# A change to a kernel

A Trainium2 kernel in Tile for eight cores. Each change is traced through the code before it is run; then its result is given, and at the end why.

## The inputs

From the reference program:

~~~python
kernel_name = 'mk_decoder_postln_d1_seqx_r8_6c7853'
~~~

The reference program's inputs, by name, type and shape, before any split over the cores:

~~~text
x: bfloat16 [32, 64, 256]
ctx_512: bfloat16 [32, 64, 64]
L0_attn_Wq: bfloat16 [256, 256]
L0_attn_bq: bfloat16 [256]
L0_attn_Wk: bfloat16 [256, 256]
L0_attn_bk: bfloat16 [256]
L0_attn_Wv: bfloat16 [256, 256]
L0_attn_bv: bfloat16 [256]
L0_attn_Wo: bfloat16 [256, 256]
L0_attn_bo: bfloat16 [256]
L0_attn_alibi_slopes: bfloat16 [16]
L0_ffn_gate_w: bfloat16 [64, 256]
L0_ffn_w_gate_up: bfloat16 [64, 352, 256]
L0_ffn_w_down: bfloat16 [64, 256, 176]
L0_ffn_ws_gate_up: bfloat16 [704, 256]
L0_ffn_ws_down: bfloat16 [256, 352]
~~~

## The kernel

This version passes the check below.

~~~python
import numpy as np
import concourse.bass as bass
from concourse import mybir
from concourse.kernels.custom_comms import mesh
BF = mybir.dt.bfloat16
F16 = mybir.dt.float16
F32 = mybir.dt.float32
ALU = mybir.AluOpType
AF = mybir.ActivationFunctionType
AX = mybir.AxisListType
C = 64
NEG = -30000.0
def input_shard_spec():
    ax = ("core_a", "core_b", "hbm")
    return {
        "x": (ax, None, None),
        "ctx_512": (ax, None, None),
        "L0_ffn_w_gate_up": (ax, None, None),
        "L0_ffn_w_down": (ax, None, None),
    }
def bc(ap, axis, n):
    u = ap.unsqueeze(axis)
    shape = list(u.shape)
    shape[axis] = n
    return u.broadcast_to(shape)
def np_bf16(a):
    import ml_dtypes
    return np.asarray(a, dtype=np.float32).astype(ml_dtypes.bfloat16)
def kernel(tc, ins, outs):
    nc = tc.nc
    G = [list(range(8))]
    V, S, PL, PE = nc.vector, nc.scalar, nc.gpsimd, nc.tensor
    p = np.arange(128)
    ident_np = np.eye(128)
    tri_np = (p[:, None] < p[None, :]).astype(np.float32)
    causal_np = np.where((p[:, None] % 64) >= np.arange(64)[None, :], 0.0, NEG).astype(np.float16)
    kmask_np = (p[:, None] // 8 % 4 == np.arange(4)[None, :]).astype(np.float32)
    words = np.concatenate([
        np_bf16(ident_np).view(np.uint16), np_bf16(tri_np).view(np.uint16),
        causal_np.view(np.uint16), kmask_np.view(np.uint16).reshape(128, 8)], 1)
    import ml_dtypes
    ctab = nc.inline_tensor(np.ascontiguousarray(words).view(ml_dtypes.bfloat16), name="ctab")
    aug = np.zeros((3, 2, 4, 4, 32), np.float32)
    aug[2, 0, :, :, 17] = 1.0
    aug[1, 1, :, :, 16] = 1.0
    pos = np.tile(np.arange(64), 4)
    posr_np = np.stack([np.ones(256), pos, -pos])
    rtab = nc.inline_tensor(np_bf16(np.concatenate([aug.reshape(3, 1024), posr_np], 1)), name="rtab")
    sel_np = (np.arange(64)[:, None, None] % 32 == np.arange(8)[None, :, None]) * np.ones((64, 8, 64))
    stab = nc.inline_tensor(np_bf16(sel_np.reshape(64, 512)), name="stab")
    with tc.sbuf_pool(name="sb", bufs=1) as sb, tc.sbuf_pool(name="wk", bufs=2) as wk, \
            tc.psum_pool(name="ps", bufs=6) as ps, tc.psum_pool(name="pa", bufs=1) as pa:
        def T(shape, dt, name, tag=None):
            return sb.tile(shape, dt, name=name, tag=tag or name)
        def PS(shape, dt, name):
            return ps.tile(shape, dt, name=name, tag="ps")
        def zero(eng, ap):
            eng.memset(ap, 0.0)
        xflat = ins["x"][:].rearrange("b s d -> (b s) d")
        dum = T([128, 8], F32, "dum")
        augt = T([128, 2, 4, 128], BF, "augt")
        posr = T([128, 256], BF, "posr")
        WqP = T([128, 2, 2, 512], BF, "WqP", tag="QT")
        V.memset(augt[:].rearrange("p a g c -> p (a g c)").bitcast(F32), 0.0)
        V.memset(posr[:].bitcast(F32), 0.0)
        V.memset(dum[:], 0.0)
        S.activation(dum[:, 0:1], dum[:, 1:2], AF.Tanh)
        x_tm = T([128, 2, 256], BF, "x_tm")
        nc.scalar.dma_start(out=x_tm[:], in_=xflat.rearrange("(t p) d -> p t d", p=128))
        WT = {n: T([128, 2, 256], BF, n + "T") for n in ("Wq", "Wk", "Wv", "Wo")}
        for n in ("Wq", "Wk", "Wv", "Wo"):
            nc.sync.dma_start_transpose(out=WT[n][:], in_=ins["L0_attn_" + n][:, :])
        ct = T([128, 328], BF, "ct")
        nc.scalar.dma_start(out=ct[:], in_=ctab[:, :])
        ident, tri = ct[:, 0:128], ct[:, 128:256]
        cmt = ct[:, 256:320].bitcast(F16)
        cft = ct[:, 320:328].bitcast(F32)
        nc.scalar.dma_start(out=augt[0:3].rearrange("p a g c -> p (a g c)"), in_=rtab[:, 0:1024])
        nc.scalar.dma_start(out=posr[0:3], in_=rtab[:, 1024:1280])
        bia = T([1, 5, 256], BF, "bia")
        for i, n in enumerate(("bq", "bk", "bv", "bo")):
            PL.dma_start(out=bia[:, i, :], in_=ins["L0_attn_" + n][:].rearrange("(o c) -> o c", o=1))
        PL.dma_start(out=bia[:, 4, 0:16], in_=ins["L0_attn_alibi_slopes"][:].rearrange("(o h) -> o h", o=1))
        ctx_dup = T([128, 4, 64], BF, "ctx_dup")
        cb2 = ins["ctx_512"][:].rearrange("b s d -> s b d")
        PL.dma_start(out=ctx_dup[0:64], in_=cb2)
        PL.dma_start(out=ctx_dup[64:128], in_=cb2)
        sel = T([64, 8, 64], BF, "sel")
        PL.dma_start(out=sel[:], in_=stab[:, :].rearrange("p (h k) -> p h k", h=8))
        gT = T([128, 2, 64], BF, "gT")
        nc.sync.dma_start_transpose(out=gT[:], in_=ins["L0_ffn_gate_w"][:, :])
        wsT = T([128, 2, 704], BF, "wsT")
        nc.sync.dma_start_transpose(out=wsT[:], in_=ins["L0_ffn_ws_gate_up"][:, :])
        wgT = T([128, 2, 2816], BF, "wgT")
        nc.sync.dma_start_transpose(out=wgT[:], in_=ins["L0_ffn_w_gate_up"][:].rearrange("e f h -> (e f) h"))
        wd_flat = ins["L0_ffn_w_down"][:].rearrange("e h f -> (e h f)")
        wd_rows = ins["L0_ffn_w_down"][:].rearrange("e h f -> (e h) f")
        wsd = T([128, 3, 256], BF, "wsd")
        for m, c0 in enumerate((0, 128, 224)):
            nc.sync.dma_start_transpose(out=wsd[:, m:m + 1, :], in_=ins["L0_ffn_ws_down"][:, c0:c0 + 128])
        wd1 = T([128, 1, 2048], BF, "wd1")
        nc.sync.dma_start_transpose(out=wd1[:], in_=wd_rows[:, 0:128])
        wd2e = T([128, 1, 1792], BF, "wd2e")
        nc.sync.dma_start_transpose(
            out=wd2e[:], in_=wd_flat[112:112 + 1792 * 176].rearrange("(r f) -> r f", f=176)[:, 0:128])
        wd2o = T([128, 1, 2048], BF, "wd2o")
        nc.sync.dma_start_transpose(out=wd2o[:], in_=wd_rows[:, 48:176])
        engs = mybir.EngineType
        with tc.manual_schedule(engines={engs.PE, engs.Activation, engs.DVE, engs.Pool}):
            zero(V, WqP[:].rearrange("p w k c -> p (w k c)").bitcast(F32))
            V_bd = T([128, 4, 8, 34], BF, "V_bd")
            zero(PL, V_bd[:].rearrange("p b m c -> p (b m c)").bitcast(F32))
            bvt = T([128, 2, 256], BF, "bvt")
            zero(PL, bvt[:].rearrange("p a c -> p (a c)").bitcast(F32))
            ctx_bd = T([128, 4, 8, 18], BF, "ctx_bd")
            zero(PL, ctx_bd[:].rearrange("p b m c -> p (b m c)").bitcast(F32))
            for tl, c in ((V_bd, 32), (ctx_bd, 16)):
                PL.memset(tl[0:64, :, :, c:c + 1], 1.0)
                PL.memset(tl[64:128, :, :, c + 1:c + 2], 1.0)
            mhalf = T([128, 2], F32, "mhalf")
            PL.memset(mhalf[:], -0.5)
            onesm = T([128, 128], BF, "onesm")
            PL.memset(onesm[:], 1.0)
            lg = T([128, 2, 66], F32, "lg")
            SENT = -3.0e38
            PL.memset(lg[:, :, 64:66], SENT)
            a16 = lambda i: augt[0:1, i].rearrange("p g (i c) -> p i g c", i=4)
            qkT = [T([128, 4, 256], BF, f"qkT{w}") for w in range(2)]
            xT = T([128, 2, 256], BF, "xT")
            xTp = PS([128, 2, 256], BF, "xTp")
            for t in range(2):
                for kt in range(2):
                    PE.transpose(xTp[:, kt, t * 128:(t + 1) * 128], x_tm[:, t, kt * 128:(kt + 1) * 128], ident)
            V.tensor_copy(xT[:], xTp[:])
            for w, n in enumerate(("Wq", "Wk")):
                for kt in range(2):
                    V.tensor_copy(
                        WqP[:, w, kt, :].rearrange("p (g i c) -> p g i c", g=4, i=4)[:, :, :, 0:16],
                        WT[n][:, kt, :].rearrange("p (i g c) -> p g i c", i=4, g=4))
                V.tensor_copy(a16(w)[:, :, :, 0:16], bia[:, w, :].rearrange("p (i g c) -> p i g c", i=4, g=4))
                V.tensor_copy(a16(w)[:, :, :, 16 + w], bia[:, 4, 0:16].rearrange("p (i g) -> p i g", i=4))
            V.tensor_copy(bvt[0:1], bia[:, 2:4, :])
            for w, n in enumerate(("Wq", "Wk")):
                for half in range(2):
                    pq = PS([128, 2, 256], F32, "pq")
                    for gg in range(2):
                        g = half * 2 + gg
                        for kt in range(2):
                            PE.matmul(pq[:, gg, :], lhsT=WqP[:, w, kt, g * 128:(g + 1) * 128], rhs=xT[:, kt, :],
                                      start=(kt == 0), stop=False)
                        PE.matmul(pq[:, gg, :], lhsT=augt[:, w, g, :], rhs=posr[:, :], start=False, stop=True)
                    if half == 0:
                        V.tensor_copy(qkT[w][:, 0:2, :], pq[:])
                    else:
                        S.copy(qkT[w][:, 2:4, :], pq[:])
            qT, kT = qkT
            Sb = [PS([128, 2, 4, 64], F32, f"S{i}") for i in range(4)]
            th = T([128, 2, 16, 64], F16, "th", tag="A0")
            for t in range(2):
                for g in range(4):
                    for bb in range(2):
                        b = 2 * t + bb
                        for i in range(4):
                            PE.matmul(Sb[i][bb * 64:bb * 64 + 64, t, g, :],
                                      lhsT=qT[32 * i:32 * i + 18, g, b * 64:(b + 1) * 64],
                                      rhs=kT[32 * i:32 * i + 18, g, b * 64:(b + 1) * 64],
                                      start=True, stop=True, skip_group_check=True)
                for i in range(4):
                    S.activation(th[:, t, 4 * i:4 * i + 4, :], Sb[i][:, t], AF.Tanh, scale=1.0 / 120.0)
            ctx_rep = T([128, 2, 8, 4, 8], BF, "ctx_rep")
            for t in range(2):
                for bb in range(2):
                    PL.tensor_copy(ctx_rep[bb * 64:bb * 64 + 64, t],
                                   bc(ctx_dup[bb * 64:bb * 64 + 64, 2 * t + bb, :].rearrange("p (g d) -> p g d", g=8), 2, 4))
            PL.tensor_copy(ctx_bd[0:64, :, :, 0:8], ctx_dup[0:64].rearrange("p b (g d) -> p b g d", g=8))
            PL.tensor_copy(ctx_bd[64:128, :, :, 8:16], ctx_dup[64:128].rearrange("p b (g d) -> p b g d", g=8))
            pv = PS([128, 4, 128], F32, "pv")
            for b in range(4):
                for h2 in range(2):
                    for kt in range(2):
                        PE.matmul(pv[h2 * 64:h2 * 64 + 64, b, :], lhsT=xT[:, kt, b * 64:(b + 1) * 64],
                                  rhs=WT["Wv"][:, kt, :].rearrange("p (m h c) -> p m h c", m=8, h=2)[:, :, h2, :],
                                  start=(kt == 0), stop=False, skip_group_check=True)
                    PE.matmul(pv[h2 * 64:h2 * 64 + 64, b, :], lhsT=posr[:, 0:64],
                              rhs=bvt[:, 0, :].rearrange("p (m h c) -> p m h c", m=8, h=2)[:, :, h2, :],
                              start=False, stop=True, skip_group_check=True)
            pvv = pv[:].rearrange("p b (m c) -> p b m c", m=8)
            S.copy(V_bd[0:64, :, :, 0:16], pvv[0:64])
            S.copy(V_bd[64:128, :, :, 16:32], pvv[64:128])
            pc = PS([128, 2, 2, 128], BF, "pc")
            for t in range(2):
                for hh in range(2):
                    PE.transpose(pc[:, t, hh, :], ctx_rep[:, t].rearrange("p g r d -> p (g r d)")[:, hh * 128:(hh + 1) * 128], ident)
            ctxT = T([128, 2, 2, 128], BF, "ctxT")
            S.copy(ctxT[:], pc[:])
            km = T([128, 2, 2, 4, 128], BF, "km")
            def make_km():
                for h in range(4):
                    V.tensor_scalar(km[:, :, :, h].rearrange("p t h c -> p (t h) c"),
                                    ctxT[:].rearrange("p t h c -> p (t h) c"), cft[:, h:h + 1], None, op0=ALU.mult)
            thm = T([128, 2, 16, 64], F16, "thm", tag="A1")
            mf = T([128, 2, 16, 32], F16, "mf")
            mx = T([128, 2, 16], F32, "mx")
            ths = T([128, 2, 16, 64], F16, "ths", tag="A2")
            Pm = T([128, 2, 16, 64], BF, "Pm", tag="A3")
            oTs = T([128, 2, 256], BF, "oTs")
            x1 = T([128, 2, 256], F32, "x1")
            x1b = T([128, 2, 256], BF, "x1b")
            x1T = T([128, 2, 256], BF, "x1T")
            r2 = T([128, 2, 256], F32, "r2")
            x2 = T([128, 2, 256], F32, "x2")
            x2b = T([128, 2, 256], BF, "x2b")
            x2l = T([128, 2, 256], BF, "x2l")
            x2T = T([128, 2, 256], BF, "x2T")
            t8 = T([128, 2, 8], F32, "t8")
            nm = T([128, 2], F32, "nm")
            ex = T([128, 2, 64], F32, "ex")
            Z = T([128, 2], F32, "Z")
            rep = T([128, 2, 66], F32, "rep")
            mask = T([128, 2, 64], BF, "mask")
            PL.memset(t8[:, :, :], SENT)
            iot = T([128, 2, C, 8], BF, "iot")
            PL.iota(iot[:], pattern=[[0, 2], [1, C], [0, 8]], base=1, channel_multiplier=0, allow_small_or_imprecise_dtypes=True)
            def ln_stats(r, nm_, t):
                st = T([128, 6], F32, f"{nm_}st{t}")
                mv = T([128, 2], F32, f"{nm_}mv{t}")
                ve = T([128, 1], F32, f"{nm_}ve{t}")
                rstd = T([128, 1], F32, f"{nm_}rstd{t}")
                V.bn_stats(st[:], r)
                V.bn_aggr(mv[:], st[:])
                V.tensor_scalar(ve[:], mv[:, 1:2], 1e-5, None, op0=ALU.add)
                PL.tensor_tensor(rstd[:], ve[:], mhalf[:, 0:1], op=ALU.pow)
                return mv, rstd
            def ln_apply(r, st, nm_, t, out_bf, out_f32=None):
                mv, rstd = st
                V.tensor_scalar(out_bf, r, mv[:, 0:1], rstd[:], op0=ALU.subtract, op1=ALU.mult)
                if out_f32 is not None:
                    nb = T([128, 1], F32, f"{nm_}nb{t}")
                    V.scalar_tensor_tensor(nb[:], mv[:, 0:1], -1.0, rstd[:], op0=ALU.mult, op1=ALU.mult)
                    S.activation(out_f32, r, AF.Identity, bias=nb[:], scale=rstd[:])
            nmxs = [T([128, 4, 32], BF, f"nmx{t}") for t in range(2)]
            for t in range(2):
                zero(PL, nmxs[t][:].rearrange("p i c -> p (i c)").bitcast(F32))
            def chain(t):
                V.tensor_tensor(thm[:, t], th[:, t], bc(cmt, 1, 16), op=ALU.add)
                V.tensor_tensor(mf[:, t], thm[:, t, :, 0:32], thm[:, t, :, 32:64], op=ALU.max)
                V.tensor_tensor(mf[:, t, :, 0:16], mf[:, t, :, 0:16], mf[:, t, :, 16:32], op=ALU.max)
                V.tensor_reduce(mx[:, t], mf[:, t, :, 0:16], axis=AX.X, op=ALU.max)
                V.tensor_tensor(ths[:, t], thm[:, t], bc(mx[:, t], 2, 64), op=ALU.subtract)
                S.activation(Pm[:, t], ths[:, t], AF.Exp, scale=30.0)
                yield
                pt = PS([128, 8, 128], BF, "pt")
                for m in range(8):
                    PE.transpose(pt[:, m, :], Pm[:, t, 2 * m:2 * m + 2, :].rearrange("p h k -> p (h k)"), ident)
                PT = wk.tile([128, 8, 128], BF, name="PT", tag="PT")
                V.tensor_copy(PT[:], pt[:])
                yield
                po = PS([128, 8, 34], F32, "po")
                for m in range(8):
                    for bb in range(2):
                        PE.matmul(po[bb * 64:bb * 64 + 64, m, :], lhsT=PT[:, m, bb * 64:bb * 64 + 64],
                                  rhs=V_bd[:, 2 * t + bb, m, :], start=True, stop=True, skip_group_check=True)
                rs = wk.tile([128, 8, 2], F32, name="rs", tag="rs")
                V.reciprocal(rs[:], po[:, :, 32:34])
                ob = wk.tile([128, 256], BF, name="ob", tag="ob")
                V.tensor_tensor(ob[:].rearrange("p (m h d) -> p m h d", m=8, h=2),
                                po[:, :, 0:32].rearrange("p m (h d) -> p m h d", h=2), bc(rs[:], 3, 16), op=ALU.mult)
                yield
                wo = PS([128, 256], F32, "wo")
                PE.matmul(wo[:], lhsT=ident, rhs=x_tm[:, t], start=True, stop=False)
                PE.matmul(wo[:], lhsT=posr[:, 0:128], rhs=bvt[:, 1, :], start=False, stop=False)
                pot = PS([128, 2, 128], BF, "pot")
                for kt in range(2):
                    PE.transpose(pot[:, kt, :], ob[:, kt * 128:(kt + 1) * 128], ident)
                V.tensor_copy(oTs[:, :, t * 128:(t + 1) * 128], pot[:])
                yield
                for kt in range(2):
                    PE.matmul(wo[:], lhsT=oTs[:, kt, t * 128:(t + 1) * 128], rhs=WT["Wo"][:, kt, :],
                              start=False, stop=(kt == 1))
                st = ln_stats(wo[:], "l1", t)
                yield
                ln_apply(wo[:], st, "l1", t, x1b[:, t], x1[:, t])
                x1Tp = PS([128, 2, 128], BF, "x1Tp")
                for hh in range(2):
                    PE.transpose(x1Tp[:, hh, :], x1b[:, t, hh * 128:(hh + 1) * 128], ident)
                V.tensor_copy(x1T[:, :, t * 128:(t + 1) * 128], x1Tp[:])
                yield
                nmx = nmxs[t]
                Px = T([128, 32, 64], BF, f"Px{t}", tag=f"Y{t}")
                pss = []
                for i in range(4):
                    if t == 1 and i >= 2:
                        pp = pa.tile([128, 2, 4, 64], F32, name=f"pss{t}{i}", tag=f"acc{i - 2}")
                    else:
                        pp = PS([128, 2, 4, 64], F32, "pss")
                    pss.append(pp)
                for hh in range(2):
                    for bb in range(2):
                        for i in range(4):
                            PE.matmul(pss[i][bb * 64:bb * 64 + 64, hh],
                                      lhsT=x1T[32 * i:32 * i + 32, hh, t * 128 + bb * 64:t * 128 + bb * 64 + 64],
                                      rhs=km[32 * i:32 * i + 32, t, hh, :, bb * 64:bb * 64 + 64],
                                      start=(hh == 0), stop=False, skip_group_check=True)
                PXT = T([128, 16, 128], BF, f"PXT{t}", tag=f"Y{2 + t}")
                flat = [p_[:].rearrange("p h r k -> p (h r) k") for p_ in pss]
                for hf in range(2):
                    for i in (2 * hf, 2 * hf + 1):
                        V.tensor_reduce(nmx[:, i, 0:8], flat[i], axis=AX.X, op=ALU.max, negate=True)
                    pnm = PS([64, 128], BF, "pnm")
                    PE.transpose(pnm[:], nmx[:, 2 * hf:2 * hf + 2, :].rearrange("p i c -> p (i c)"), ident)
                    yield
                    nmT = T([64, 128], BF, f"nmT{t}{hf}")
                    V.tensor_copy(nmT[:], pnm[:])
                    for i2 in range(2):
                        PE.matmul(flat[2 * hf + i2], lhsT=nmT[32 * i2:32 * i2 + 8, :], rhs=sel[32 * i2:32 * i2 + 8],
                                  start=False, stop=True, skip_group_check=True)
                    for i in (2 * hf, 2 * hf + 1):
                        S.activation(Px[:, i * 8:i * 8 + 8], flat[i], AF.Exp, scale=float(1.0 / np.sqrt(8.0)))
                yield
                for hf in range(2):
                    pt = PS([128, 8, 128], BF, "ptx")
                    for m in range(8):
                        PE.transpose(pt[:, m, :], Px[:, 16 * hf + 2 * m:16 * hf + 2 * m + 2, :].rearrange("p h k -> p (h k)"), ident)
                    if hf == 0:
                        V.tensor_copy(PXT[:, 8 * hf:8 * hf + 8], pt[:])
                    else:
                        S.copy(PXT[:, 8 * hf:8 * hf + 8], pt[:])
                    yield
                pox = PS([128, 16, 18], F32, "pox")
                for m in range(16):
                    i, hh, rp = m // 4, m // 2 % 2, m % 2
                    for bb in range(2):
                        PE.matmul(pox[bb * 64:bb * 64 + 64, hh * 8 + i * 2 + rp, :], lhsT=PXT[:, m, bb * 64:bb * 64 + 64],
                                  rhs=ctx_bd[:, 2 * t + bb, hh * 4 + i, :], start=True, stop=True, skip_group_check=True)
                rx = wk.tile([128, 16, 2], F32, name="rx", tag="rx")
                V.reciprocal(rx[:], pox[:, :, 16:18])
                xo = wk.tile([128, 256], F32, name="xo", tag="xo")
                V.tensor_tensor(xo[:].rearrange("p (m h d) -> p m h d", m=16, h=2),
                                pox[:, :, 0:16].rearrange("p m (h d) -> p m h d", h=2), bc(rx[:], 3, 8), op=ALU.mult)
                V.tensor_tensor(r2[:, t], xo[:], x1[:, t], op=ALU.add)
                st = ln_stats(r2[:, t], "l2", t)
                yield
                ln_apply(r2[:, t], st, "l2", t, x2b[:, t], x2[:, t])
                x2Tp = PS([128, 2, 128], BF, "x2Tp")
                for hh in range(2):
                    PE.transpose(x2Tp[:, hh, :], x2b[:, t, hh * 128:(hh + 1) * 128], ident)
                V.tensor_copy(x2T[:, :, t * 128:(t + 1) * 128], x2Tp[:])
                yield
                plg = PS([128, 64], F32, "plg")
                for hh in range(2):
                    PE.matmul(plg[:], lhsT=x2T[:, hh, t * 128:(t + 1) * 128], rhs=gT[:, hh, :], start=(hh == 0), stop=(hh == 1))
                V.tensor_copy(lg[:, t, 0:64], plg[:])
                t8r = T([128, 8], F32, f"t8r{t}")
                V.max(t8r[:], lg[:, t, 0:64])
                V.tensor_copy(t8[:, t, 0:6], t8r[:, 0:6])
                V.match_replace(rep[:, t, :], in_to_replace=t8[:, t, :], in_values=lg[:, t, :], imm_value=3.0e38)
                V.tensor_scalar(mask[:, t], rep[:, t, 0:64], 3.0e38, None, op0=ALU.is_equal)
                V.tensor_scalar(nm[:, t:t + 1], t8r[:, 0:1], -1.0, None, op0=ALU.mult)
                S.activation(ex[:, t, :], lg[:, t, 0:64], AF.Exp, bias=nm[:, t:t + 1], accum_out=Z[:, t:t + 1])
                yield
            pgs = {}
            def shared_up(t):
                for m, c0 in enumerate((0, 128, 224)):
                    if t == 0:
                        pgs[m] = PS([128, 2, 256], F32, "pgs")
                    for gu in range(2):
                        for hh in range(2):
                            PE.matmul(pgs[m][:, gu, t * 128:(t + 1) * 128], lhsT=wsT[:, hh, gu * 352 + c0:gu * 352 + c0 + 128],
                                      rhs=x2T[:, hh, t * 128:(t + 1) * 128], start=(hh == 0), stop=(hh == 1))
            chains = [chain(0), chain(1)]
            def step(t):
                next(chains[t], None)
            NSTEP = 14
            step(0)
            step(1)
            make_km()
            step(0)
            for k in range(2, NSTEP):
                step(0)
                if k == NSTEP - 1:
                    shared_up(0)
                step(1)
                if k == 7:
                    zero(PL, wsd[0:32, 2, :].bitcast(F32))
                    for ap in (wd2e[0:16, 0, :], wd2e[64:128, 0, :], wd2o[0:64, 0, :], wd2o[64:80, 0, :]):
                        zero(PL, ap.bitcast(F32))
            step(1)
            shared_up(1)
            for t in range(2):
                for _ in chains[t]:
                    raise AssertionError("chain not finished")
            S.activation(dum[:, 2:3], ex[:, 1, 0:1], AF.Silu)
            em = T([128, 2, 64], F32, "em")
            SS = T([128, 2], F32, "SS")
            den = T([128, 2], F32, "den")
            wgt = T([128, 2, 4, 2, 8], BF, "wgt")
            rank = T([128, 2, 4, 2, 8], BF, "rank")
            prk = PS([128, 2, 64], F32, "prk")
            PE.matmul(prk[:, 0, :], lhsT=tri, rhs=mask[:, 0, :], start=True, stop=True)
            PE.matmul(prk[:, 1, :], lhsT=tri, rhs=mask[:, 1, :], start=True, stop=False)
            PE.matmul(prk[:, 1, :], lhsT=onesm[:, :], rhs=mask[:, 0, :], start=False, stop=True)
            jes = lambda ap: ap.rearrange("p (s j e) -> p j e s", s=8, j=4)
            for t in range(2):
                V.scalar_tensor_tensor(rank[:, t], jes(prk[:, t]), 1.0, jes(mask[:, t]), op0=ALU.add, op1=ALU.mult)
            P = T([128, 2, 4, 2, C, 8], BF, "P")
            xsend = [T([128, 8, 2, 128], BF, f"xsend{j}", tag=f"XS{j}") for j in range(4)]
            xrecv = [T([128, 8, 2, 128], BF, f"xrecv{j}", tag=f"A{j}") for j in range(4)]
            ysend = [T([128, 8, 256], BF, f"ysend{j}", tag=f"XS{j}") for j in range(4)]
            yrecv = [T([128, 8, 256], BF, f"yrecv{j}", tag=f"Y{j}") for j in range(4)]
            sact = T([128, 3, 256], BF, "sact")
            QT = T([128, 2, 4, 8, 128], BF, "QT")
            acc = {}
            def make_p(j):
                for t in range(2):
                    V.tensor_tensor(P[:, t, j], iot[:], bc(rank[:, t, j], 2, C), op=ALU.is_equal)
            def dispatch(j):
                for hf in range(2):
                    for hh in range(2):
                        pd = PS([128, 4, 2, 64], F32, "pd")
                        for t in range(2):
                            PE.matmul(pd[:], lhsT=x2b[:, t, hh * 128:(hh + 1) * 128],
                                      rhs=P[:, t, j].rearrange("p e c s -> p s e c")[:, hf * 4:hf * 4 + 4],
                                      start=(t == 0), stop=(t == 1))
                        dst = xsend[j][:, hf * 4:hf * 4 + 4, hh, :]
                        src = pd[:].rearrange("p s e c -> p s (e c)")
                        if hh == 0 and hf == 0:
                            V.tensor_copy(dst, src)
                        else:
                            S.copy(dst, src)
                mesh.tile_mesh_alltoall_device(tc, xrecv[j][:].rearrange("p r h c -> p r (h c)"),
                                               xsend[j][:].rearrange("p r h c -> p r (h c)"),
                                               "R p S f -> S p R f", replica_groups=G, stream=f"x{j}")
            def shared_act():
                for m in range(3):
                    ssil = wk.tile([128, 256], BF, name="ssil", tag="ob")
                    S.activation(ssil[:], pgs[m][:, 0, :], AF.Silu)
                    V.tensor_tensor(sact[:, m, :], pgs[m][:, 1, :], ssil[:], op=ALU.mult)
            def shared_down():
                for t in range(2):
                    acc[t] = pa.tile([128, 256], F32, name=f"acc{t}", tag=f"acc{t}")
                    for m in range(3):
                        PE.matmul(acc[t][:], lhsT=sact[:, m, t * 128:(t + 1) * 128], rhs=wsd[:, m, :], start=(m == 0), stop=False,
                                  skip_group_check=True)
                    for r in (x2b, x2l):
                        PE.matmul(acc[t][:], lhsT=ident, rhs=r[:, t], start=False, stop=False, skip_group_check=True)
            Qs = {}
            def make_q(j):
                for t in range(2):
                    Q = wk.tile([128, 128, 8], BF, name="Q", tag="Q")
                    V.tensor_tensor(Q[:].rearrange("p (e c) s -> p e c s", e=2), P[:, t, j], bc(wgt[:, t, j], 2, C), op=ALU.mult)
                    Qs[t] = Q
            def make_qt(j):
                for t in range(2):
                    pq = PS([128, 8, 128], BF, "pqt")
                    for R in range(8):
                        PE.transpose(pq[:, R, :], Qs[t][:, :, R], ident)
                    S.copy(QT[:, t, j], pq[:])
                if j < 3:
                    make_q(j + 1)
            def combine(t, j):
                for R in range(8):
                    PE.matmul(acc[t][:], lhsT=QT[:, t, j, R, :], rhs=yrecv[j][:, R, :], start=False,
                              stop=(j == 3 and R == 7), skip_group_check=True)
            acts = {j: {} for j in range(4)}
            def glu(gu, tag):
                sg = wk.tile([128, 8, C], BF, name="sg", tag="sg")
                a = wk.tile([128, 8, C], BF, name=tag, tag=tag)
                S.activation(sg[:], gu[0][:], AF.Silu)
                V.tensor_tensor(a[:], gu[1][:], sg[:], op=ALU.mult)
                return a
            def up_rem(j):
                gu = []
                for k in range(2):
                    pg = PS([128, 8, C], F32, f"pr{k}")
                    for hh in range(2):
                        for e2 in range(2):
                            c0 = (2 * j + e2) * 352 + k * 176 + 112
                            PE.matmul(pg[e2 * 64:e2 * 64 + 64], lhsT=wgT[:, hh, c0:c0 + 64],
                                      rhs=xrecv[j][:, :, hh, e2 * 64:(e2 + 1) * 64], start=(hh == 0), stop=(hh == 1))
                    gu.append(pg)
                acts[j]["r"] = glu(gu, "a2")
            def up_main(j):
                for e2 in range(2):
                    e = 2 * j + e2
                    gu = []
                    for k in range(2):
                        pg = PS([128, 8, C], F32, f"pg{k}")
                        for hh in range(2):
                            PE.matmul(pg[:], lhsT=wgT[:, hh, e * 352 + k * 176:e * 352 + k * 176 + 128],
                                      rhs=xrecv[j][:, :, hh, e2 * 64:(e2 + 1) * 64], start=(hh == 0), stop=(hh == 1))
                        gu.append(pg)
                    acts[j][e2] = glu(gu, f"a1{e2}")
            def down(j):
                for rp in range(4):
                    py = PS([128, 2, 256], F32, "py")
                    for r2_ in range(2):
                        r = rp * 2 + r2_
                        for e2 in range(2):
                            e = 2 * j + e2
                            PE.matmul(py[e2 * 64:e2 * 64 + 64, r2_, :], lhsT=acts[j][e2][:, r, :], rhs=wd1[:, 0, e * 256:(e + 1) * 256],
                                      start=True, stop=False, skip_group_check=True)
                        for e2 in range(2):
                            e = 2 * j + e2
                            w2 = wd2e if e2 == 0 else wd2o
                            PE.matmul(py[e2 * 64:e2 * 64 + 64, r2_, :], lhsT=acts[j]["r"][:, r, :], rhs=w2[:, 0, e * 256:(e + 1) * 256],
                                      start=False, stop=True, skip_group_check=True)
                    if rp % 2 == 0:
                        V.tensor_copy(ysend[j][:, rp * 2:rp * 2 + 2, :], py[:])
                    else:
                        S.copy(ysend[j][:, rp * 2:rp * 2 + 2, :], py[:])
                mesh.tile_mesh_alltoall_device(tc, yrecv[j][:], ysend[j][:], "R p S f -> S p R f", replica_groups=G, stream=f"y{j}")
            o = outs[0][:].rearrange("b s d -> (b s) d").rearrange("(r t p) d -> t p r d", p=128, t=2)
            of = T([128, 2, 256], BF, "of")
            def finish(t):
                st = ln_stats(acc[t][:], "l3", t)
                ln_apply(acc[t][:], st, "l3", t, of[:, t])
                every = T([128, 8, 256], BF, f"every{t}")
                for p0 in (0, 64):
                    mesh.tile_mesh_allgather_device(tc, every[p0:p0 + 64], of[p0:p0 + 64, t], "R p f -> S p R f",
                                                    replica_groups=G, stream=f"o{t}{p0}")
                    (nc.sync if p0 == 0 else nc.scalar).dma_start(out=o[t][p0:p0 + 64], in_=every[p0:p0 + 64])
            make_p(0)
            for t in range(2):
                PL.tensor_tensor(x2l[:, t], x2[:, t], x2b[:, t], op=ALU.subtract)
            make_p(1)
            dispatch(0)
            make_p(2)
            dispatch(1)
            make_p(3)
            dispatch(2)
            V.tensor_tensor(em[:], ex[:], mask[:], op=ALU.mult)
            V.tensor_reduce(SS[:], em[:], axis=AX.X, op=ALU.add)
            V.scalar_tensor_tensor(den[:], Z[:], 1e-20, SS[:], op0=ALU.mult, op1=ALU.add)
            V.reciprocal(den[:], den[:])
            for t in range(2):
                V.tensor_scalar(wgt[:, t], jes(em[:, t]), den[:, t:t + 1], None, op0=ALU.mult)
            dispatch(3)
            make_q(0)
            shared_act()
            up_rem(0)
            up_main(0)
            shared_down()
            up_rem(1)
            up_main(1)
            make_qt(0)
            down(0)
            up_rem(2)
            up_main(2)
            make_qt(1)
            down(1)
            up_rem(3)
            up_main(3)
            make_qt(2)
            combine(0, 0)
            down(2)
            make_qt(3)
            down(3)
            for t, j in ((1, 0), (0, 1), (0, 2), (1, 1), (0, 3), (1, 2), (1, 3)):
                combine(t, j)
                if j == 3:
                    finish(t)
~~~

## The check

Each version is built for the chip and then run in the instruction-level simulator with its race detector on. The run must end, and the outputs must be finite and agree with the reference within bounds. A version can fail by a data race, a semaphore race, a deadlock, NaN or inf, wrong values, a read of memory that it has not written, or a refusal by the build. The simulator fills memory that was never written with NaN and refuses most reads of bytes that still belong to an earlier tile. Tile gives a tile its slot at its first write; tiles of one tag take their slots in the order in which the code first writes them, while other ready work may be reordered; a deadlock over slots is found when the kernel is built.

## Change 1, to the kernel above

~~~diff
--- before.py
+++ after.py
@@ -9,6 +9,7 @@
 AF = mybir.ActivationFunctionType
 AX = mybir.AxisListType
 C = 64
+CAP = 24
 NEG = -30000.0
 def input_shard_spec():
     ax = ("core_a", "core_b", "hbm")
@@ -35,17 +36,18 @@
     tri_np = (p[:, None] < p[None, :]).astype(np.float32)
     causal_np = np.where((p[:, None] % 64) >= np.arange(64)[None, :], 0.0, NEG).astype(np.float16)
     kmask_np = (p[:, None] // 8 % 4 == np.arange(4)[None, :]).astype(np.float32)
-    words = np.concatenate([
-        np_bf16(ident_np).view(np.uint16), np_bf16(tri_np).view(np.uint16),
-        causal_np.view(np.uint16), kmask_np.view(np.uint16).reshape(128, 8)], 1)
-    import ml_dtypes
-    ctab = nc.inline_tensor(np.ascontiguousarray(words).view(ml_dtypes.bfloat16), name="ctab")
-    aug = np.zeros((3, 2, 4, 4, 32), np.float32)
+    pos = np.tile(np.arange(64), 4)
+    posr_np = np.zeros((128, 256))
+    posr_np[0], posr_np[1], posr_np[2] = 1.0, pos, -pos
+    aug = np.zeros((128, 2, 4, 4, 32), np.float32)
     aug[2, 0, :, :, 17] = 1.0
     aug[1, 1, :, :, 16] = 1.0
-    pos = np.tile(np.arange(64), 4)
-    posr_np = np.stack([np.ones(256), pos, -pos])
-    rtab = nc.inline_tensor(np_bf16(np.concatenate([aug.reshape(3, 1024), posr_np], 1)), name="rtab")
+    import ml_dtypes
+    words = np.concatenate([
+        np_bf16(ident_np).view(np.uint16), np_bf16(tri_np).view(np.uint16), causal_np.view(np.uint16),
+        np_bf16(posr_np).view(np.uint16), kmask_np.view(np.uint16).reshape(128, 8)], 1)
+    ctab = nc.inline_tensor(np.ascontiguousarray(words).view(ml_dtypes.bfloat16), name="ctab")
+    rtab = nc.inline_tensor(np_bf16(aug.reshape(128, 1024)), name="rtab")
     sel_np = (np.arange(64)[:, None, None] % 32 == np.arange(8)[None, :, None]) * np.ones((64, 8, 64))
     stab = nc.inline_tensor(np_bf16(sel_np.reshape(64, 512)), name="stab")
     with tc.sbuf_pool(name="sb", bufs=1) as sb, tc.sbuf_pool(name="wk", bufs=2) as wk, \
@@ -59,24 +61,21 @@
         xflat = ins["x"][:].rearrange("b s d -> (b s) d")
         dum = T([128, 8], F32, "dum")
         augt = T([128, 2, 4, 128], BF, "augt")
-        posr = T([128, 256], BF, "posr")
         WqP = T([128, 2, 2, 512], BF, "WqP", tag="QT")
-        V.memset(augt[:].rearrange("p a g c -> p (a g c)").bitcast(F32), 0.0)
-        V.memset(posr[:].bitcast(F32), 0.0)
         V.memset(dum[:], 0.0)
-        S.activation(dum[:, 0:1], dum[:, 1:2], AF.Tanh)
         x_tm = T([128, 2, 256], BF, "x_tm")
         nc.scalar.dma_start(out=x_tm[:], in_=xflat.rearrange("(t p) d -> p t d", p=128))
         WT = {n: T([128, 2, 256], BF, n + "T") for n in ("Wq", "Wk", "Wv", "Wo")}
         for n in ("Wq", "Wk", "Wv", "Wo"):
             nc.sync.dma_start_transpose(out=WT[n][:], in_=ins["L0_attn_" + n][:, :])
-        ct = T([128, 328], BF, "ct")
+        ct = T([128, 584], BF, "ct")
         nc.scalar.dma_start(out=ct[:], in_=ctab[:, :])
         ident, tri = ct[:, 0:128], ct[:, 128:256]
         cmt = ct[:, 256:320].bitcast(F16)
-        cft = ct[:, 320:328].bitcast(F32)
-        nc.scalar.dma_start(out=augt[0:3].rearrange("p a g c -> p (a g c)"), in_=rtab[:, 0:1024])
-        nc.scalar.dma_start(out=posr[0:3], in_=rtab[:, 1024:1280])
+        posr = ct[:, 320:576]
+        cft = ct[:, 576:584].bitcast(F32)
+        nc.scalar.dma_start(out=augt[:].rearrange("p a g c -> p (a g c)"), in_=rtab[:, :])
+        S.activation(dum[:, 0:1], dum[:, 1:2], AF.Tanh)
         bia = T([1, 5, 256], BF, "bia")
         for i, n in enumerate(("bq", "bk", "bv", "bo")):
             PL.dma_start(out=bia[:, i, :], in_=ins["L0_attn_" + n][:].rearrange("(o c) -> o c", o=1))
@@ -148,7 +147,7 @@
                         for kt in range(2):
                             PE.matmul(pq[:, gg, :], lhsT=WqP[:, w, kt, g * 128:(g + 1) * 128], rhs=xT[:, kt, :],
                                       start=(kt == 0), stop=False)
-                        PE.matmul(pq[:, gg, :], lhsT=augt[:, w, g, :], rhs=posr[:, :], start=False, stop=True)
+                        PE.matmul(pq[:, gg, :], lhsT=augt[:, w, g, :], rhs=posr, start=False, stop=True)
                     if half == 0:
                         V.tensor_copy(qkT[w][:, 0:2, :], pq[:])
                     else:
@@ -221,6 +220,7 @@
             PL.memset(t8[:, :, :], SENT)
             iot = T([128, 2, C, 8], BF, "iot")
             PL.iota(iot[:], pattern=[[0, 2], [1, C], [0, 8]], base=1, channel_multiplier=0, allow_small_or_imprecise_dtypes=True)
+            PL.memset(iot[:, :, CAP:, :], -999.0)
             def ln_stats(r, nm_, t):
                 st = T([128, 6], F32, f"{nm_}st{t}")
                 mv = T([128, 2], F32, f"{nm_}mv{t}")
@@ -402,6 +402,14 @@
             jes = lambda ap: ap.rearrange("p (s j e) -> p j e s", s=8, j=4)
             for t in range(2):
                 V.scalar_tensor_tensor(rank[:, t], jes(prk[:, t]), 1.0, jes(mask[:, t]), op0=ALU.add, op1=ALU.mult)
+            pcn = PS([128, 64], F32, "pcn")
+            for t in range(2):
+                PE.matmul(pcn[:], lhsT=onesm[:, :], rhs=mask[:, t, :], start=(t == 0), stop=(t == 1))
+            cnt = T([1, 64], BF, "cnt")
+            S.copy(cnt[:], pcn[0:1, :])
+            cnts = T([1, 8, 64], BF, "cnts")
+            mxc = T([1, 1], F32, "mxc")
+            mxi = T([1, 1], mybir.dt.int32, "mxi")
             P = T([128, 2, 4, 2, C, 8], BF, "P")
             xsend = [T([128, 8, 2, 128], BF, f"xsend{j}", tag=f"XS{j}") for j in range(4)]
             xrecv = [T([128, 8, 2, 128], BF, f"xrecv{j}", tag=f"A{j}") for j in range(4)]
@@ -410,9 +418,9 @@
             sact = T([128, 3, 256], BF, "sact")
             QT = T([128, 2, 4, 8, 128], BF, "QT")
             acc = {}
-            def make_p(j):
+            def make_p(j, rk):
                 for t in range(2):
-                    V.tensor_tensor(P[:, t, j], iot[:], bc(rank[:, t, j], 2, C), op=ALU.is_equal)
+                    V.tensor_tensor(P[:, t, j], iot[:], bc(rk[:, t, j], 2, C), op=ALU.is_equal)
             def dispatch(j):
                 for hf in range(2):
                     for hh in range(2):
@@ -455,12 +463,10 @@
                     for R in range(8):
                         PE.transpose(pq[:, R, :], Qs[t][:, :, R], ident)
                     S.copy(QT[:, t, j], pq[:])
-                if j < 3:
-                    make_q(j + 1)
-            def combine(t, j):
+            def combine(t, j, last=False):
                 for R in range(8):
                     PE.matmul(acc[t][:], lhsT=QT[:, t, j, R, :], rhs=yrecv[j][:, R, :], start=False,
-                              stop=(j == 3 and R == 7), skip_group_check=True)
+                              stop=(last and R == 7), skip_group_check=True)
             acts = {j: {} for j in range(4)}
             def glu(gu, tag):
                 sg = wk.tile([128, 8, C], BF, name="sg", tag="sg")
@@ -511,22 +517,22 @@
                 mesh.tile_mesh_alltoall_device(tc, yrecv[j][:], ysend[j][:], "R p S f -> S p R f", replica_groups=G, stream=f"y{j}")
             o = outs[0][:].rearrange("b s d -> (b s) d").rearrange("(r t p) d -> t p r d", p=128, t=2)
             of = T([128, 2, 256], BF, "of")
+            every = [T([128, 8, 256], BF, f"every{t}") for t in range(2)]
             def finish(t):
                 st = ln_stats(acc[t][:], "l3", t)
                 ln_apply(acc[t][:], st, "l3", t, of[:, t])
-                every = T([128, 8, 256], BF, f"every{t}")
-                for p0 in (0, 64):
-                    mesh.tile_mesh_allgather_device(tc, every[p0:p0 + 64], of[p0:p0 + 64, t], "R p f -> S p R f",
+                for p0, n in (((0, 128),) if t == 0 else ((0, 64), (64, 64))):
+                    mesh.tile_mesh_allgather_device(tc, every[t][p0:p0 + n], of[p0:p0 + n, t], "R p f -> S p R f",
                                                     replica_groups=G, stream=f"o{t}{p0}")
-                    (nc.sync if p0 == 0 else nc.scalar).dma_start(out=o[t][p0:p0 + 64], in_=every[p0:p0 + 64])
-            make_p(0)
+                    (nc.sync if p0 == 0 else nc.scalar).dma_start(out=o[t][p0:p0 + n], in_=every[t][p0:p0 + n])
+            make_p(0, rank)
             for t in range(2):
                 PL.tensor_tensor(x2l[:, t], x2[:, t], x2b[:, t], op=ALU.subtract)
-            make_p(1)
+            make_p(1, rank)
             dispatch(0)
-            make_p(2)
+            make_p(2, rank)
             dispatch(1)
-            make_p(3)
+            make_p(3, rank)
             dispatch(2)
             V.tensor_tensor(em[:], ex[:], mask[:], op=ALU.mult)
             V.tensor_reduce(SS[:], em[:], axis=AX.X, op=ALU.add)
@@ -536,6 +542,7 @@
                 V.tensor_scalar(wgt[:, t], jes(em[:, t]), den[:, t:t + 1], None, op0=ALU.mult)
             dispatch(3)
             make_q(0)
+            mesh.tile_mesh_allgather_device(tc, cnts[:], cnt[:], "R p f -> S p R f", replica_groups=G, stream="n")
             shared_act()
             up_rem(0)
             up_main(0)
@@ -543,19 +550,46 @@
             up_rem(1)
             up_main(1)
             make_qt(0)
+            make_q(1)
             down(0)
             up_rem(2)
             up_main(2)
             make_qt(1)
+            make_q(2)
             down(1)
             up_rem(3)
             up_main(3)
             make_qt(2)
+            make_q(3)
+            V.tensor_reduce(mxc[:], cnts[:].rearrange("p r e -> p (r e)"), axis=AX.X, op=ALU.max)
+            V.tensor_copy(mxi[:], mxc[:])
             combine(0, 0)
             down(2)
             make_qt(3)
             down(3)
             for t, j in ((1, 0), (0, 1), (0, 2), (1, 1), (0, 3), (1, 2), (1, 3)):
-                combine(t, j)
+                combine(t, j, j == 3)
                 if j == 3:
                     finish(t)
+            load = nc.values_load(mxi[0:1, 0:1], min_val=0, max_val=256)
+            rank2 = T([128, 2, 4, 2, 8], BF, "rank2")
+            def extra(n):
+                V.tensor_scalar(rank2[:].rearrange("p t j e s -> p (t j e s)"), rank[:].rearrange("p t j e s -> p (t j e s)"),
+                                -float(CAP * n), None, op0=ALU.add)
+                for j in range(4):
+                    make_p(j, rank2)
+                    dispatch(j)
+                    make_q(j)
+                    make_qt(j)
+                    up_rem(j)
+                    up_main(j)
+                    down(j)
+                    for t in range(2):
+                        combine(t, j, j == 3)
+                for t in range(2):
+                    finish(t)
+                if (n + 1) * CAP < 256:
+                    with tc.If(load > (n + 1) * CAP):
+                        extra(n + 1)
+            with tc.If(load > CAP):
+                extra(1)
~~~

### Trace

1. The diff, in order.
 - `CAP = 24`, while `C = 64` stays.
 - Tables: `ctab` gains 256 columns of `posr_np` (584 in all); `rtab` becomes a full 128x1024.
 - `posr` becomes a view `ct[:, 320:576]` and `cft` moves to `576:584`; the memsets of `augt` and `posr` go; the Tanh warm-up moves down.
 - `iot[:, :, CAP:, :]` is set to -999.
 - `pcn` (PSUM tag `ps`), `cnt`, `cnts`, `mxc` and `mxi` are new.
 - `make_p` takes the rank tile; `make_q(j + 1)` leaves `make_qt`; `combine` takes `last`.
 - `every` is made once per t; `finish(0)` gathers 128 partitions at once.
 - An allgather on stream "n" is new, then a reduce to `mxi`, `values_load`, `rank2`, and a nested `extra(n)` under `tc.If`, which calls `make_p`, `dispatch`, `make_q`, `make_qt`, `up_rem`, `up_main`, `down`, `combine` and `finish` again.

2. Tables. Widths are 128 + 128 + 64 + 256 + 8 = 584, matching `T([128, 584], BF, "ct")`. The fp32 view at column 576 starts at byte 1152, a multiple of 4. Does any row of `augt` or `posr` lose its zero fill? `aug` is now (128, 2, 4, 4, 32) zeros with rows 1 and 2 set, and `in_=rtab[:, :]` writes all 128 partitions; `posr_np` is 128x256 with rows 0 to 2 set. Row 0 of `augt` is later overwritten by the `a16(w)` copies, ordered behind the DMA by tile dependencies. All bytes have a writer.

3. Tanh on `dum`. `V.memset(dum[:], 0.0)` still precedes `S.activation(dum[:, 0:1], dum[:, 1:2], AF.Tanh)`. Only its place in the ScalarE stream changes.

4. Slot numbers. `iota` with base 1 gives c + 1, so c = 0..23 holds 1..24 and c = 24..63 holds -999, which bf16 rounds to -1000. Can a rank equal that? First pass ranks are 0..256; `rank2` is rank - 24n with n at most 10, so it lies between -240 and 232, exact in bf16. Unselected tokens give 0 or -24n, neither in 1..24. In round 1, rank 25 becomes 1 and takes slot 0; rank 48 becomes 24 and takes slot 23. The partition of tokens is right.

5. Count. `pcn` is the ones-matmul of both masks, so each row is the count per expert, at most 256, exact in bf16. `cnt` copies row 0 of PSUM through ScalarE, which may read PSUM. The gather fills `cnts[1, 8, 64]`; its max goes to `mxc` in fp32, then to int32. All cores see the same 512 counts, so all take the same branch. Six choices of 64 over 256 tokens average 256 * 6 / 64 = 24 per expert, so some expert is above 24 in practice and `extra(1)` would matter at run time.

6. PSUM slots. Tag `ps` has 6 buffers. At `pcn`, `pgs` holds 3 and `prk` 1, so `pcn` is a fifth. `prk` is released after the rank operations and `pcn` after `S.copy(cnt[:], ...)`, before `dispatch(0)` needs `pd`. No shortage.

7. `make_q` reordering. `wk` has 2 buffers for tag `Q`. `make_q(0)` fills both; `make_qt(0)` transposes both, then `make_q(1)` takes the slots. The sequence 0, 1, 2, 3 is what the old nested call gave. In the extra rounds `make_q(j)` is followed at once by `make_qt(j)`, which closes this too.

8. Accumulator. `acc[t]` starts in `shared_down`; `combine` never uses start. After `finish`, an extra `combine` adds with start=False to the same bank. As the Trainium skill's PSUM page states, a matmul without `first_mm` adds where the bit is set, and VectorE reads leave the bits alone. The bank is held by `acc0` or `acc1` alone, so nothing clears the bits. The second `finish` therefore normalises the full sum.

9. `every`. Two rounds write the same tile: the second gather must come behind the output DMA's read. Tile dependencies order the local side; the remote handshake lies inside `mesh`, whose lines are not printed. The same holds for streams `x{j}`, `y{j}` and `o{t}{p0}` used a second time; no verdict rests on them.

10. Tiles used again in `extra`. `xrecv[j]` holds tag `A{j}`, last of its users (`th`, `thm`, `ths`, `Pm` came before). `yrecv[j]` is last on `Y{j}`. `QT` is last on tag `QT` after `WqP`. `P` has its own tag. These may be rewritten freely.

11. `xsend` and `ysend`. Both lists are made once: `xsend{j}` with `tag=f"XS{j}"` and `ysend{j}` with the same `tag=f"XS{j}"`, in pool `sb` with bufs=1. One slot per j serves both. In the kernel before the change the order is `dispatch(0)` writing and sending `xsend[0]`, then `down(0)` writing `ysend[0]`; the release of `xsend[0]` follows its alltoall, so `ysend[0]` gets the slot.

12. With the change, j = 0: `dispatch(0)` first-writes `xsend[0]` and takes slot XS0. `down(0)` first-writes `ysend[0]` and needs XS0. When may `xsend[0]` be released? A tile's release depends on all its accessors. `extra(1)` calls `dispatch(0)`, whose `dst = xsend[j][:, hf * 4:hf * 4 + 4, hh, :]` names the same Python tile object, and whose alltoall reads it. The release of `xsend[0]` thus comes after the `extra` block.

13. Can `extra` come before the first `down(0)`? The block writes `acc` through `combine` after the first pass's `combine` and `finish`, and its `down(0)` writes `ysend[0]` after the first `down(0)`. The first-pass `combine(0, 0)` needs `yrecv[0]`, which needs the alltoall of `ysend[0]`, which needs slot XS0. The ring is: `ysend[0]` write waits for the release of `xsend[0]`; the release waits for the extra `dispatch(0)`; that stands in program order and in the `If` behind the first `down(0)`. The order is also fixed under `manual_schedule`.

14. Does re-creating a tile break the ring? `extra` allocates no new `xsend` or `ysend`; only `rank2` and names inside helpers are made there. Nor does an untaken branch help, since the accesses are traced at build time whether or not `load > CAP`. For j = 1, 2 and 3 the ring is the same with XS1, XS2 and XS3, so no tag offers a way out.

15. Weighing. Tables, ranks, counts and accumulation hold. The collective stream reuse and the remote timing of `every` stay open. The slot ring on `XS0` is certain on every schedule and met while the kernel is built, at the first write of `ysend[0]` in `down(0)`. The forecast is a deadlock over slots found by the build.

Verdict before the run: it deadlocks (chance of passing: 5 in 100).

### Result

The version deadlocked.

~~~text
concourse.bass_interp.DeadlockException: Deadlock detected!
Tile ysend0_812 (needed by I-1066, InstTensorCopy from kernel.py::514) is waiting for a slot of tag 'XS0' of pool 'sb' (bufs=1); all of that tag's slots are held by xsend0_804.
Tile pg0_1118 (needed by I-1119, InstMatmult from kernel.py::495) is waiting for a slot of tag 'ps' of pool 'ps' (bufs=6); all of that tag's slots are held by pr0_1104, pr1_1109, py_1057, py_1067, py_1077, py_1087.
If the tiles on a line above must be live at the same time, raise bufs= for their tag or give some of them another tag.
Core 0, ins I-1086, InstTensorCopy from kernel.py::514 deadlocked waiting for instruction I-1066, InstTensorCopy from kernel.py::514 to start in instruction I-1086
Core 0, ins I-1096, InstTensorCopy from kernel.py::516 deadlocked waiting for instruction I-1076, InstTensorCopy from kernel.py::516 to start in instruction I-1096
Core 0, ins I-1102, InstRemoteDMABroadcastHostgenTriggerAnt from custom_comms/mesh.py::144 deadlocked waiting for instruction I-1096, InstTensorCopy from kernel.py::516 to complete in instruction I-1102
Core 0, ins I-1102, InstRemoteDMABroadcastHostgenTriggerAnt from custom_comms/mesh.py::144 deadlocked waiting for instruction I-1076, InstTensorCopy from kernel.py::516 to complete in instruction I-1102
Core 0, ins I-1102, InstRemoteDMABroadcastHostgenTriggerAnt from custom_comms/mesh.py::144 deadlocked waiting for instruction I-1086, InstTensorCopy from kernel.py::514 to complete in instruction I-1102
Core 0, ins I-1102, InstRemoteDMABroadcastHostgenTriggerAnt from custom_comms/mesh.py::144 deadlocked waiting for instruction I-1066, InstTensorCopy from kernel.py::514 to complete in instruction I-1102
Core 0, ins I-1103, InstRemoteWaitInc from custom_comms/mesh.py::156 deadlocked waiting for instruction I-1102, InstRemoteDMABroadcastHostgenTriggerAnt from custom_comms/mesh.py::144 to complete in instruction I-1103
[cut]
~~~

## Trying a fix

Steps 11 to 14 found it: `ysend0_812`, needed by I-1066 in `down(0)`, waits for tag `XS0`, held by `xsend0_804` because `extra` names it again. The four `py` tiles on tag `ps` only follow. Each round must own its send tiles, for every `XS{j}`.

~~~diff
--- before.py
+++ after.py
@@ -578,4 +578,6 @@
                                 -float(CAP * n), None, op0=ALU.add)
                 for j in range(4):
+                    xsend[j] = T([128, 8, 2, 128], BF, f"xsend{j}", tag=f"XS{j}")
+                    ysend[j] = T([128, 8, 256], BF, f"ysend{j}", tag=f"XS{j}")
                     make_p(j, rank2)
                     dispatch(j)
~~~

The first-pass tiles now have their last use in the first pass, and each round writes new `xsend`, then new `ysend`, in that order on one slot, so the ring is gone at no cost in space. The risk is what the deadlock hid: repeated streams inside nested `tc.If` blocks, remote writes into `xrecv`, `yrecv` and `every` a second time, and slots first taken inside an arm. Those handshakes are in unprinted lines, so the odds are moderate. Chance of passing: 56 in 100.

The patched version passed the check.

The run confirms that the ring over all four `XS{j}` slots is gone and that the repeated streams pass; whether an arm of `tc.If` was taken is not shown, and the patched version was not run on a chip. The patch cures the fault and gives up no part of the change. Separate tags for `ysend` would be another place to mend, at 16 KiB more per partition.

## Why change 1 failed

The rule that decides the case, from the message and the code, is that a tile holds its slot until its last traced access, and an access inside a `tc.If` counts whether or not the arm is taken. Before the change, each `xsend[j]` had its last access in the alltoall of its only `dispatch(j)`, ahead of `down(j)`, so the slot was free in time for `ysend[j]`.

On a chip. The build stops while the instructions are being ordered, so no program exists and nothing reaches a chip.

The trace in hindsight. Steps 11 to 13 decided it. Step 14 says "only `rank2` and names inside helpers are made there", but `rank2 = T(...)` stands before `def extra(n)`, so in the failing version the block makes only tiles inside helpers. The conclusion is untouched.

Step 9 left the unprinted `mesh` lines open. The patched version keeps the shared `every` and the reused streams, and the check passed it. The result does not show whether the extra rounds were executed. In the failing version the slot ring came first, so nothing was learned there about either point.

To carry over. When a change calls a helper a second time on tiles made once outside it, check every tag that those tiles share with others: the second use postpones their release, and where that leaves no slot of the tag free, a tile first written between the two uses, and needed before the second, waits for ever, even when the second use stands in an `If`.
